# A change to a kernel

A Trainium2 kernel in raw Bass. Each change is traced through the code before it is run; then its result is given, and at the end why.

## The inputs

The reference program's inputs, by name, type and shape:

~~~text
x: float32 [6250, 256]
src: int32 [100000]
dst: int32 [100000]
edge_attr_64: float32 [100000, 64]
edge_type_6: int32 [100000]
edge_weight: float32 [100000]
node_type_3: int32 [6250]
L0_gnn_ln_g: float32 [256]
L0_gnn_ln_b: float32 [256]
L0_gnn_Wq: float32 [256, 256]
L0_gnn_bq: float32 [256]
L0_gnn_Wk: float32 [256, 256]
L0_gnn_bk: float32 [256]
L0_gnn_Wv: float32 [256, 256]
L0_gnn_bv: float32 [256]
L0_gnn_Wo: float32 [256, 256]
L0_gnn_bo: float32 [256]
L0_gnn_Wdk: float32 [256, 64]
L0_gnn_bdk: float32 [256]
L0_gnn_Wdv: float32 [256, 64]
L0_gnn_bdv: float32 [256]
L1_gnn_Wk: float32 [3, 256, 256]
L1_gnn_bk: float32 [3, 256]
L1_gnn_Wq: float32 [3, 256, 256]
L1_gnn_bq: float32 [3, 256]
L1_gnn_Wv: float32 [3, 256, 256]
L1_gnn_bv: float32 [3, 256]
L1_gnn_Wa: float32 [3, 256, 256]
L1_gnn_ba: float32 [3, 256]
L1_gnn_rel_pri: float32 [6, 4]
L1_gnn_rel_att: float32 [6, 4, 64, 64]
L1_gnn_rel_msg: float32 [6, 4, 64, 64]
L1_gnn_skip: float32 [3]
L1_gnn_ln_g: float32 [3, 256]
L1_gnn_ln_b: float32 [3, 256]
~~~

## The kernel

This version passes the check below. Parts that the changes do not touch are left out, as marked.

~~~python
from contextlib import ExitStack
import numpy as np
import concourse.bass as bass
from concourse import mybir
F32 = mybir.dt.float32
F32R = mybir.dt.float32r
BF16 = mybir.dt.bfloat16
I32 = mybir.dt.int32
ALU = mybir.AluOpType
ACT = mybir.ActivationFunctionType
AX = mybir.AxisListType.X
ds = bass.ds
P = 128
N, E, D, R = 6250, 100000, 256, 64
TYPES, RELS, HEADS = 3, 6, 4
DK = D // HEADS
HALF = D // P
EPS = 1e-5
CUTOFF = 5.0
SUB = 21
SEG = SUB * RELS
PER_GROUP = 6
GROUP = SUB * PER_GROUP
GROUPS = -(-N // GROUP)
SUBS = GROUPS * PER_GROUP
NP = GROUPS * GROUP
MINI = 16
MINIS = E // MINI
PER_PART = 800
EP = P * PER_PART
REAL_PARTS = E // PER_PART
T0, T1 = 4, 3
CH0, CH1 = T0 * P, T1 * P
U = 8
# ... lines 35 to 37 left out
PARTS = 3
Q_ROW = PARTS * D + 2
SUB_ROWS, SUB_COLS = 100, 3
# ... lines 41 to 44 left out
    def slot(self, depth):
        return self.off % depth
# ... lines 47 to 57 left out
def wait(eng, sem, item, lag=0, per=1, extra=0):
    value = item.count(lag, per, extra)
    if not (isinstance(value, int) and value <= 0):
        eng.wait_ge(sem, value)
def hold(eng, held, sem, value):
    eng.wait_ge(sem, value)
    eng.sem_inc(held, 1)
def wait_slot(eng, sems, item, dmas=1):
    eng.wait_ge(sems[item.slot(item.unroll)], item.round() * (16 * dmas))
# ... lines 67 to 85 left out
def run_chunks(eng, steps, stages):
    most = max(lag for lag, _ in stages)
    for s in range(2 * U):
        for lag, f in stages:
            if s >= lag:
                f(Item(s // U, s % U - lag, U))
    with eng.Fori(2, steps) as i:
        for u in range(U):
            for lag, f in stages:
                f(Item(i, u - lag, U))
    for e in range(most):
        for lag, f in stages:
            if e < lag:
                f(Item(steps, e - lag, U))
def halves(ap):
    return ap.rearrange("(c p) n -> p c n", p=P)
def build(nc, x, rec, edge_feat_t, node_type, w0, out):
    with ExitStack() as top:
        def sem(name):
            return nc.alloc_semaphore(name=name)
        def sems(name, n):
            return [sem(f"{name}{k}") for k in range(n)]
        def keep(name, shape, dt=F32):
            return top.enter_context(nc.sbuf_tensor(name, shape, dt))
        def dram(name, shape, dt=F32):
# ... lines 111 to 118 stand in the diff
        agg_d = dram("agg0_table", [(GROUPS + 1) * GROUP, D])
        x1_d, h1_d = dram("x1", [NP, D]), dram("h1", [NP, D])
        kv1_d = dram("kv1_table", [NP, 2 * D])
        qrel_d = dram("q_by_relation", [NP * RELS, D])
        acc_d = dram("acc1_table", [(SUBS + 1) * SEG, HEADS * (DK + 1)])
        ident = keep("ident", [P, P])
# ... lines 125 to 130 left out
        before = nc.snapshot_sems()
# ... lines 132 to 136 left out
        c.update(w1=w1, w1_loaded=w1_loaded)
        edges_0(nc, c)
        nc.clear_and_free_semaphores(nc.allocated_since(before))
        nc.all_engine_barrier()
        nodes_1(nc, c)
        edges_1(nc, c)
        nodes_out(nc, c)
# ... lines 144 to 149 stand in the diff
        rec_in = sb("rec_in", [P, PER_PART, 4], I32)
        rec_out = sb("rec_out", [P, PER_PART, 4])
        key = sb("key", [P, PER_PART])
# ... lines 153 to 207 stand in the diff
                def link(ins):
                    ins.then_inc(link_sem, 1)
                    links[0] += 1
                    dve.wait_ge(link_sem, links[0])
                dve.memset(half_pi[:], float(np.pi) / 2).then_inc(filled, 1)
# ... lines 213 to 215 left out
                for table, fill in ((c["lo0"], MINIS), (c["lo1"], MINIS), (c["n0"], 1), (c["n1"], 1)):
                    link(dve.memset(table, fill))
                dve.wait_ge(loaded, 16)
# ... lines 219 to 228 stand in the diff
                dve.tensor_copy(rec_out[:, :, 2], key[:])
                dve.wait_ge(cosine_ready, 1)
# ... lines 231 to 252 stand in the diff
                dve.tensor_reduce(lo0_f[:], lo_f.rearrange("o (g j) -> o g j", j=PER_GROUP), AX, ALU.min)
                link(dve.tensor_reduce(hi0_f[:], hi_f[:].rearrange("o (g j) -> o g j", j=PER_GROUP), AX, ALU.max))
                dve.tensor_copy(c["lo0"][:, 0:GROUPS], lo0_f[:])
                link(dve.tensor_tensor(hi0_f[:], hi0_f[:], lo0_f[:], ALU.subtract))
                m0, m1 = CH0 // MINI, CH1 // MINI
                a0, a1 = c["n0"][:, 0:GROUPS], c["n1"][:, 0:SUBS]
                link(dve.tensor_scalar(a0, hi0_f[:], float(m0 - 1), None, ALU.add))
                link(dve.tensor_scalar(a0, a0, m0.bit_length() - 1, None, ALU.arith_shift_right))
# ... lines 261 to 270 left out
def nodes_0(nc, c):
    sem, sems = c["sem"], c["sems"]
    w0 = c["w0"]
    UN = 4
    with ExitStack() as ctx:
        def sb(name, shape, dt=F32):
            return ctx.enter_context(nc.sbuf_tensor(name, shape, dt))
        def ps(name, shape):
            return ctx.enter_context(nc.psum_tensor(name, shape, F32))
# ... lines 280 to 291 left out
        kv = [sb(f"kv0{k}", [GROUP, 2 * D]) for k in range(4)]
# ... lines 293 to 313 left out
        held = sem("node0_held")
        with nc.Block() as block:
            @block.sync
            def _(sp):
# ... lines 318 to 325 left out
                def store_kv(it):
                    k = it.slot(4)
                    wait(sp, kv_ready, it)
                    sp.dma_start(c["kv0_d"][ds(it.index * GROUP, GROUP), :], kv[k][:]).then_inc(kv_stored[k], 16)
# ... lines 330 to 343 left out
            def _(pool):
                pool.wait_ge(w_loaded, 80)
                def residual(it):
                    k = it.slot(4)
                    wait(pool, h_ready, it)
                    if not (isinstance(it.i, int) and it.index < UN):
                        pool.wait_ge(xh_stored[k], it.round(0) * 16)
                    pool.tensor_tensor(xhs[k][:], xs[k][:], hs[k][:], ALU.add).then_inc(xh_sum, 1)
                    wait(pool, xh_sum, it)
                    pool.tensor_tensor(xhs[k][:], xhs[k][:], b_o[0:GROUP, :], ALU.add).then_inc(xh_ready, 1)
                def last_part(it):
                    k = it.slot(4)
                    wait(pool, q_second, it)
                    pool.tensor_tensor(q_parts[k][0:GROUP, 2 * D:3 * D], q_rest[k][:], q_parts[k][0:GROUP, D:2 * D],
                                       ALU.subtract).then_inc(q_last, 1)
                run_stages(pool, GROUPS, ((2, residual), (8, last_part)), UN)
            @block.scalar
            def _(act):
                act.wait_ge(w_loaded, 80)
                def root(a):
                    def f(it):
                        k = it.slot(4)
                        wait(act, mean_ready[a], it)
                        wait(act, shift_ready[a], it, 4)
                        act.activation(std[a][k][:], mv[a][k][:, 1:2], ACT.Sqrt,
                                       bias=c["eps"][0:GROUP, :]).then_inc(std_ready[a], 1)
# ... lines 370 to 403 left out
            def _(dve):
# ... lines 405 to 414 left out
                    def f(it):
                        k = it.slot(4)
                        if a == 0:
                            wait_slot(dve, x_loaded, it)
                        else:
                            wait(dve, h_ready, it)
                        dve.bn_stats(stat[a][k][:], src[k][:]).then_inc(stat_ready[a], 1)
                    return f
                def moments(a):
                    def f(it):
                        k = it.slot(4)
                        wait(dve, stat_ready[a], it)
                        dve.sem_inc(held, 1)
                        wait(dve, shift_ready[a], it, 4)
                        dve.sem_inc(held, 1)
                        dve.bn_aggr(mv[a][k][:], stat[a][k][:]).then_inc(mean_ready[a], 1)
                    return f
                def inverse(a):
                    def f(it):
                        k = it.slot(4)
                        wait(dve, std_ready[a], it)
                        wait(dve, h_ready if a == 0 else xn_ready, it, 4)
                        dve.reciprocal(rstd[a][k][:], std[a][k][:]).then_inc(rstd_ready[a], 1)
                    return f
                def offset(a):
                    def f(it):
                        k = it.slot(4)
                        wait(dve, rstd_ready[a], it)
                        dve.scalar_tensor_tensor(shift[a][k][:], mv[a][k][:, 0:1], -1.0, rstd[a][k][:],
                                                 ALU.mult, ALU.mult).then_inc(shift_ready[a], 1)
# ... lines 445 to 464 left out
            def _(pe):
                pe.wait_ge(w_loaded, 80)
                def turn(it):
                    k = it.slot(4)
                    wait(pe, xn_ready, it)
                    wait(pe, xnT_ready, it, 2, per=HALF)
                    for j in range(HALF):
                        ins = pe.transpose(xnT_p[k % 2][:, j, :], xn[k][:, j * P:(j + 1) * P],
                                           c["ident"][0:GROUP, 0:GROUP])
                    ins.then_inc(xnT_turned, 1)
                def project(it):
                    k = it.slot(4)
                    wait(pe, xnT_ready, it, per=HALF)
                    wait(pe, q_ready, it, 2)
                    wait(pe, kv_ready, it, 2)
                    for j in range(HALF):
                        pe.matmul(q_p[k % 2][:], xnT[k][:, j, :], w_qkv[:, j, 0:D], start=j == 0, stop=j == HALF - 1)
                    for j in range(HALF):
                        ins = pe.matmul(kv_p[k % 2][:], xnT[k][:, j, :], w_qkv[:, j, D:3 * D],
                                        start=j == 0, stop=j == HALF - 1)
                    ins.then_inc(qkv_summed, 1)
                run_stages(pe, GROUPS, ((4, turn), (5, project)), UN)
def edges_0(nc, c):
    sem, sems = c["sem"], c["sems"]
    w0 = c["w0"]
    with ExitStack() as ctx:
        def sb(name, shape, dt=F32):
            return ctx.enter_context(nc.sbuf_tensor(name, shape, dt))
        def ps(name, shape, dt=F32):
            return ctx.enter_context(nc.psum_tensor(name, shape, dt))
        PAIR = T0 // 2
        TILE_ORDER = tuple(h * PAIR + t for t in range(PAIR) for h in range(2))
        BIAS_REST = 32
# ... lines 498 to 502 left out
        rec = [sb(f"rec{k}", [P, T0, 4]) for k in range(U)]
        feat = [sb(f"feat{k}", [P, PAIR, P]) for k in range(U)]
        lead = [sb(f"feat_lead{k}", [P, PAIR, P], F32R) for k in range(2)]
        rest = [sb(f"feat_rest{k}", [P, PAIR, P], F32R) for k in range(2)]
        q_blk = [sb(f"q_blk{k}", [P, Q_ROW], BF16) for k in range(U)]
        keep = [sb(f"keep{k}", [GROUP, 1]) for k in range(U)]
        kv = [sb(f"kv{k}", [P, T0, 2 * D]) for k in range(U)]
# ... lines 510 to 525 left out
        lead_ready, rest_ready = sem("feat_lead_ready"), sem("feat_rest_ready")
        loaded, gathered = sems("edge0_loaded", U), sems("kv0_gathered", U)
        keep_ready, hot_ready, hot_w_ready = sem("keep_ready"), sem("hot_ready"), sem("hot_weighted")
        hotT_turned, hotT_ready = sem("hotT_turned"), sem("hotT_ready")
        gates_summed, gates_ready = sem("gates_summed"), sem("gates_ready")
        qe_ready, qk_ready, attn_ready = sem("qe_ready"), sem("qk_ready"), sem("attn_ready")
        attn_act_ready, weight_ready = sem("attn_act_ready"), sem("weight_ready")
        msg_ready, msg_summed, total_ready = sem("msg_ready"), sem("msg_summed"), sem("total_ready")
        stored, held = sem("total_stored"), sem("edge0_held")
        LOADS = 3
        def first_of(s):
            return q_blk[s][:, PARTS * D:Q_ROW].bitcast(F32)
        with nc.Block() as block:
            @block.sync
            def _(sp):
                sp.wait_ge(filled, 1)
                for h in range(2):
                    sp.dma_start(w_raw[h * R:(h + 1) * R, :], w0["w_edge"]).then_inc(w_loaded, 16)
                    for row in (h * R, h * R + BIAS_REST):
                        sp.dma_start(b_raw[row:row + 1, :], w0["b_edge"]).then_inc(w_loaded, 16)
                steps = chunk_steps(sp, c["steps0"])
                blk, k_in, first, n, at, quad, row, done = (
# ... lines 548 to 551 left out
                def load(it):
# ... lines 553 to 560 left out
                    col = sp.snap(quad, min_val=0, max_val=(EP - CH0) // T0)
# ... lines 562 to 564 left out
                    sp.sem_inc(held, 1)
                    sp.dma_start(rec[k][:], c["rec_d"][ds(edge, CH0), :].rearrange("(p t) f -> p t f", t=T0)
                                 ).then_inc(loaded[k], 16)
                    sp.dma_start(feat[k][:], c["edge_feat_t"][:, :, ds(col, P)]).then_inc(loaded[k], 16)
                    sp.dma_start(q_blk[k][:], c["q0_d"][ds(node * P, P), :]).then_inc(loaded[k], 16)
# ... lines 570 to 582 left out
                def store(it):
# ... lines 584 to 586 left out
                    sp.sem_inc(held, 1)
                    wait(sp, stored, it, 1, per=16)
                    sp.sem_inc(held, 1)
                    sp.dma_start(c["agg_d"][ds(b * GROUP, GROUP), :], total[k][:]).then_inc(stored, 16)
                run_chunks(sp, steps, ((0, load), (5, store)))
                sp.wait_ge(stored, Item(steps, -1, U).count(per=16))
                sp.sem_inc(held, 1)
                sp.wait_ge(c["w1_loaded"], 16 * len(c["w1"]))
# ... lines 595 to 622 stand in the diff
                def split_lead(it):
                    k, s = it.slot(2), it.slot(U)
                    wait_slot(act, loaded, it, LOADS)
                    wait(act, gates_summed, it, 2, per=T0)
                    act.copy(lead[k][:], feat[s][:]).then_inc(lead_ready, 1)
                def hot_out(it):
# ... lines 629 to 632 left out
                def attn_silu(it):
                    k = it.slot(2)
                    wait(act, attn_ready, it)
                    wait(act, weight_ready, it, 2)
                    act.activation(attn_act[k][:], attn[k][:], ACT.Silu).then_inc(attn_act_ready, 1)
                def gates_silu(half):
                    def f(it):
# ... lines 640 to 645 stand in the diff
                            act.activation(gates[k][:, t, :], gates_p[t][:], ACT.Silu).then_inc(gates_ready, 1)
                    return f
                def weigh_hot(it):
                    k = it.slot(2)
                    wait(act, weight_ready, it)
                    wait(act, msg_summed, it, 2)
                    for t in range(T0):
# ... lines 653 to 660 stand in the diff
                dve.memset(ones[:], 1.0).then_inc(filled, 1)
                for k in range(U):
                    dve.memset(total[k][:], 0.0).then_inc(filled, 1)
                dve.wait_ge(filled, U + 2)
                dve.tensor_copy(ones_r[:], ones[:])
                dve.tensor_copy(ident16[:], c["ident"][:])
# ... lines 667 to 671 left out
                dve.tensor_tensor(w_rest[:], w_raw[:], w_lead[:], ALU.subtract).then_inc(w_ready, 1)
                for h in range(2):
                    row = slice(h * R + BIAS_REST, h * R + BIAS_REST + 1)
                    dve.tensor_tensor(b_rows[row, :], b_raw[row, :], b_lead[row, :], ALU.subtract).then_inc(w_ready, 1)
                steps = chunk_steps(dve, c["steps0"])
                def one_hot(it):
                    s = it.slot(U)
                    wait_slot(dve, loaded, it, LOADS)
                    wait(dve, hot_w_ready, it, 4)
                    dve.scalar_tensor_tensor(hot[it.slot(4)][:],
                                             c["iota"][:].rearrange("p (o n) -> p o n", o=1).to_broadcast([P, T0, GROUP]),
                                             first_of(s), rec[s][:, :, 1:2].to_broadcast([P, T0, GROUP]),
                                             ALU.add, ALU.is_equal).then_inc(hot_ready, 1)
                def same_block(it):
# ... lines 686 to 688 left out
                    dve.tensor_tensor(keep[s][:], first_of(s)[0:GROUP], first_of(last)[0:GROUP],
                                      ALU.is_equal).then_inc(keep_ready, 1)
                def q_times_k(it):
                    k, s = it.slot(2), it.slot(U)
# ... lines 693 to 698 stand in the diff
                    dve.sem_inc(held, 1)
                    wait(dve, qk_ready, it)
                    dve.sem_inc(held, 1)
                    for t in range(T0):
                        ins = dve.tensor_tensor_reduce(qk[k][:, t, :], qk[k][:, t, :], gates[k][:, t, 0:D], 1.0, 0.0,
                                                       ALU.mult, ALU.add, attn[k][:, t:t + 1])
                    ins.then_inc(attn_ready, 1)
                def add_total(it):
# ... lines 707 to 709 left out
                    wait(dve, stored, it, U, per=16)
                    wait(dve, total_ready, it, 1)
                    dve.scalar_tensor_tensor(total[s][:], total[it.prev().slot(U)][:], keep[s][:],
                                             sum_p[:, k, :], ALU.mult, ALU.add).then_inc(total_ready, 1)
                def weights(it):
                    k, s = it.slot(2), it.slot(U)
                    wait(dve, attn_act_ready, it)
                    wait(dve, hot_w_ready, it, 2)
                    dve.tensor_tensor(weight[k][:], attn_act[k][:], rec[s][:, :, 3], ALU.mult).then_inc(weight_ready, 1)
# ... lines 719 to 728 stand in the diff
                steps = chunk_steps(pe, c["steps0"])
                def turn(it):
                    wait(pe, hot_ready, it)
                    wait(pe, hotT_ready, it, 1)
                    for t in range(T0):
                        ins = pe.transpose(hotT_p[:, t, :], hot[it.slot(4)][:, t, :], ident16[:])
                    ins.then_inc(hotT_turned, 1)
                def edge_gates(it):
                    k = it.slot(2)
                    wait(pe, rest_ready, it)
                    for pair in range(PAIR):
                        for at in (2 * pair, 2 * pair + 1):
                            if not (isinstance(it.i, int) and it.index == 0):
                                pe.wait_ge(gates_ready, it.count(2, T0, at + 1))
# ... lines 743 to 749 left out
                        for t, rows in tiles:
                            pe.matmul(gates_p[t][:], rest[k][rows, pair, :], w_lead[rows, :],
                                      start=False, stop=True).then_inc(gates_summed, 1)
                def q_of_edges(it):
                    k, s = it.slot(2), it.slot(U)
                    wait(pe, hotT_ready, it)
                    wait(pe, qk_ready, it, 1)
# ... lines 757 to 761 left out
                def sum_messages(it):
                    k = it.slot(2)
                    wait(pe, hot_w_ready, it)
                    wait(pe, msg_ready, it)
# ... lines 766 to 771 left out
def nodes_1(nc, c):
    sem, sems = c["sem"], c["sems"]
    w0 = c["w0"]
    UN = 4
    KINDS = TYPES * HALF
    with ExitStack() as ctx:
        def sb(name, shape, dt=F32):
            return ctx.enter_context(nc.sbuf_tensor(name, shape, dt))
        def ps(name, shape):
            return ctx.enter_context(nc.psum_tensor(name, shape, F32))
        w_o, w_raw, a_raw, prior = (c["w1"][name] for name in ("w_o", "w_kvq1", "a_rel", "prior"))
# ... lines 783 to 801 left out
        kv = [sb(f"kv1{k}", [GROUP, 2 * D]) for k in range(4)]
# ... lines 803 to 815 left out
        loaded, bias_got = sems("node1_loaded", UN), sems("b_kvq_gathered", UN)
# ... lines 817 to 825 left out
        held = sem("node1_held")
        LOADS = 4
        with nc.Block() as block:
            @block.sync
            def _(sp):
                def load(it):
# ... lines 832 to 834 left out
                    sp.sem_inc(held, 1)
# ... lines 836 to 869 left out
            def _(pool):
                def gather(it):
                    k = it.slot(4)
                    wait_slot(pool, loaded, it, LOADS)
                    pool.sem_inc(held, 1)
                    wait(pool, q_ready, it, 4)
                    pool.sem_inc(held, 1)
                    pool.indirect_dma_start(bias[k][:], None, w0["b_kvq1"],
                                            bass.IndirectOffsetOnAxis(ap=kind_col[k][:], axis=0)
                                            ).then_inc(bias_got[k], 16)
                run_stages(pool, GROUPS, ((1, gather),), UN)
            @block.scalar
            def _(act):
# ... lines 883 to 922 left out
            def _(dve):
# ... lines 924 to 999 left out
            def _(pe):
# ... lines 1001 to 1021 left out
                def project(it):
# ... lines 1023 to 1026 left out
                    def sum_parts(dst, cols):
                        for a in range(KINDS):
                            lead, rest = (x[k][:, a // HALF, a % HALF, :] for x in (hT_lead, hT_rest))
# ... lines 1030 to 1058 left out
def edges_1(nc, c):
    sem, sems = c["sem"], c["sems"]
    w0 = c["w0"]
    with ExitStack() as ctx:
        def sb(name, shape, dt=F32):
            return ctx.enter_context(nc.sbuf_tensor(name, shape, dt))
        def ps(name, shape, dt=F32):
            return ctx.enter_context(nc.psum_tensor(name, shape, dt))
        spread_head = sb("spread_head", [HEADS * PARTS, HEADS, SEG], BF16)
        identity = sb("ident_bf16", [P, P], BF16)
        rec = [sb(f"rec1{k}", [P, T1, 4]) for k in range(U)]
# ... lines 1070 to 1072 left out
        kv = [sb(f"kv1c{k}", [P, T1, 2 * D]) for k in range(U)]
# ... lines 1074 to 1080 left out
        rest = [[sb(f"score_rest{k}{j}", [P, T1, HEADS]) for j in range(PARTS - 1)] for k in range(2)]
        parts = [sb(f"score_parts{k}", [P, T1, PARTS, HEADS], BF16) for k in range(2)]
        partsT = [sb(f"score_partsT{k}", [PARTS * HEADS, CH1], BF16) for k in range(2)]
        junk = [sb(f"masked_scores{k}", [SEG, HEADS, CH1]) for k in range(2)]
# ... lines 1085 to 1100 left out
        loaded, gathered = sems("edge1_loaded", U), sems("kv1_gathered", U)
        dist_ready, mask_ready, local_ready, hot_ready, hotT_ready = sem("dist1"), sem("mask1"), sem("local1"), sem("hot1"), sem("hotT1")
        qe_ready, qk_ready, score_ready = sem("qe1"), sem("qk1"), sem("score1")
# ... lines 1104 to 1109 left out
        stored, held = sem("acc_stored"), sem("edge1_held")
        LOADS = 4
# ... lines 1112 to 1172 left out
                def gather(it):
                    k = it.slot(U)
                    wait_slot(pool, loaded, it, LOADS)
                    pool.sem_inc(held, 1)
                    wait(pool, wv_ready, it, U)
                    pool.sem_inc(held, 1)
                    for t in range(T1):
                        pool.indirect_dma_start(
                            kv[k][:, t, :], None, c["kv1_d"],
                            bass.IndirectOffsetOnAxis(ap=rec[k][:, t, 0:1].bitcast(I32), axis=0)
                        ).then_inc(gathered[k], 16)
# ... lines 1184 to 1238 left out
                dve.tensor_copy(identity[:], c["ident"][:]).then_inc(filled, 1)
# ... lines 1240 to 1259 left out
                    def f(it):
                        k = it.slot(2)
                        if j == 0:
                            wait(dve, score_ready, it)
                            wait(dve, partsT_turned, it, 2)
                        else:
                            dve.wait_ge(split_ready, it.count(1, 4, 2 * j))
                        src = score[it.slot(4)] if j == 0 else rest[k][j - 1]
                        dve.tensor_copy(parts[k][:, :, j, :], src[:]).then_inc(split_ready, 1)
                    return f
                def rest_part(j):
                    def f(it):
                        k = it.slot(2)
                        dve.wait_ge(split_ready, it.count(1, 4, 2 * j + 1))
                        src = score[it.slot(4)] if j == 0 else rest[k][j - 1]
                        if j == 0:
                            dve.tensor_tensor(rest[k][0][:], src[:], parts[k][:, :, j, :],
                                              ALU.subtract).then_inc(split_ready, 1)
                        else:
                            dve.tensor_tensor(parts[k][:, :, j + 1, :], src[:], parts[k][:, :, j, :],
                                              ALU.subtract).then_inc(split_ready, 1)
                    return f
                def maxima(h):
                    def f(it):
                        k, s = it.slot(2), it.slot(U)
                        if h == 0:
                            wait(dve, spread_ready, it)
                            dve.sem_inc(held, 1)
                            wait(dve, mask_ready, it)
                            dve.sem_inc(held, 1)
                            wait(dve, top_ready, it, 2, per=HEADS)
                            dve.sem_inc(held, 1)
                            wait(dve, peak_ready, it, U)
                            dve.sem_inc(held, 1)
                        dve.tensor_tensor_reduce(junk[k][:, h, :], score_p[:, h, :], mask[it.slot(4)][:], 1.0, -BIG,
                                                 ALU.add, ALU.max, top[s][:, h:h + 1]).then_inc(top_ready, 1)
# ... lines 1296 to 1382 left out
def nodes_out(nc, c):
    sem, sems = c["sem"], c["sems"]
    w0 = c["w0"]
    UN = 8
    with ExitStack() as ctx:
        def sb(name, shape, dt=F32):
            return ctx.enter_context(nc.sbuf_tensor(name, shape, dt))
        def ps(name, shape):
            return ctx.enter_context(nc.psum_tensor(name, shape, F32))
# ... lines 1392 to 1432 left out
        loaded, typed_got = sems("out_loaded", UN), sems("typed_gathered", UN)
# ... lines 1434 to 1443 left out
        stored, held = sems("out_stored", UN), sem("out_held")
        LOADS, WEIGHTS = 5, 4
# ... lines 1446 to 1453 left out
        with nc.Block() as block:
            @block.sync
            def _(sp):
# ... lines 1457 to 1484 left out
            def _(pool):
                def gather(it):
                    k = it.slot(UN)
                    wait_slot(pool, loaded, it, LOADS)
                    pool.sem_inc(held, 1)
                    wait(pool, affine_ready, it, UN)
                    pool.sem_inc(held, 1)
                    pool.indirect_dma_start(typed[k][:], None, w0["typed"],
                                            bass.IndirectOffsetOnAxis(ap=kind_col[k][:], axis=0)
                                            ).then_inc(typed_got[k], 16)
                    wait(pool, res_ready, it, UN)
                    pool.tensor_tensor(xh[k][:], x1[k][:], h1[k][:], ALU.add).then_inc(xh_ready, 1)
# ... lines 1497 to 1517 left out
            def _(act):
# ... lines 1519 to 1542 left out
            def _(dve):
# ... lines 1544 to 1621 left out
                def variance(it):
# ... lines 1623 to 1626 left out
                    dve.sem_inc(held, 1)
# ... lines 1628 to 1633 left out
                def shifts(it):
                    k = it.slot(UN)
                    wait(dve, rstd_ready, it)
                    dve.scalar_tensor_tensor(shift[k][:], mv[k][:, 0:1], -1.0, rstd[k][:],
                                             ALU.mult, ALU.mult).then_inc(shift_ready, 1)
                def finish(it):
# ... lines 1640 to 1644 left out
                    dve.scalar_tensor_tensor(res[k][:], normed[k][:], count[k][:, 1:2], xh[k][:],
                                             ALU.mult, ALU.add).then_inc(res_ready, 1)
# ... lines 1647 to 1650 left out
            def _(pe):
                pe.wait_ge(w_loaded, 16 * WEIGHTS)
                pe.wait_ge(filled, 1)
                def turn(it):
# ... lines 1655 to 1661 left out
                    for pair in range(PAIRS):
                        if pair == 0:
                            wait(pe, meanT_act, it, 1, per=2)
# ... lines 1665 to 1674 left out
                def relate(it):
                    k = it.slot(2)
                    wait(pe, meanT_act, it, per=2)
# ... lines 1678 to 1694 left out
def device_arrays(a):
    def f(name):
        return np.ascontiguousarray(a[name])
# ... lines 1698 to 1701 left out
    rec = np.empty((EP, 4), np.int32)
# ... lines 1703 to 1707 left out
    prior = np.empty((P, HALF, RELS), np.float32)
# ... lines 1709 to 1721 left out
    return {
        "x": padded(f("x"), NP),
        "rec": rec,
        "edge_feat_t": np.ascontiguousarray(
            padded(f("edge_attr_64"), EP).reshape(EP // T0, 2, T0 // 2, R).transpose(1, 3, 2, 0)).reshape(
                2 * R, T0 // 2, EP // T0),
        "node_type": padded(f("node_type_3").astype(np.int32, copy=False), NP)[None, :],
        "w_qkv": np.concatenate([f("L0_gnn_Wq").T, f("L0_gnn_Wk").T, f("L0_gnn_Wv").T], 1),
        "b_qkv": np.concatenate([f("L0_gnn_bq"), f("L0_gnn_bk"), f("L0_gnn_bv")])[None, :],
        "b_o": f("L0_gnn_bo")[None, :],
        "gamma_t": np.ascontiguousarray(f("L0_gnn_ln_g").reshape(HALF, P).T),
        "beta_t": np.ascontiguousarray(f("L0_gnn_ln_b").reshape(HALF, P).T),
        "w_edge": np.concatenate([f("L0_gnn_Wdk").T, f("L0_gnn_Wdv").T], 1),
# ... lines 1735 to 1740 stand in the diff
        "b_kvq1": np.concatenate([f("L1_gnn_bk"), f("L1_gnn_bv"), f("L1_gnn_bq")], 1),
        "a_rel": a_rel,
        "m_rel": m_rel,
        "prior": prior,
        "par1": par1.reshape(2 * P, 3 * SUBS),
        "spread_head": spread_head.reshape(PARTS * HEADS, HEADS, SEG).astype(mybir.dt.np(BF16)),
# ... lines 1747 to 1764 left out
~~~

## The check

Each version is built for the chip and then run in the instruction-level simulator with its race detector on. The run must end, and the outputs must be finite and agree with the reference within bounds. A version can fail by a data race, a semaphore race, a deadlock, NaN or inf, wrong values, a read of memory that it has not written, or a refusal by the build. The simulator fills memory that was never written with NaN and refuses most reads of bytes that still belong to an earlier tile.

## Change 1, to the kernel above

~~~diff
--- before.py
+++ after.py
@@ -111,8 +111,7 @@
             return nc.dram_tensor(name, shape, dt, kind="Internal").ap()
         rec_d = dram("edge_records", [EP, 4])
         key_d = dram("segment_keys", [1, EP])
-        span_d = dram("mini_spans", [2, MINIS])
-        range_d = dram("block_ranges", [2, SUBS])
+        reach_d = dram("mini_reach", [2 * REAL_PARTS, PER_PART // MINI])
         q0_d = dram("q0_table", [GROUPS * P, Q_ROW], BF16)
         kv0_d = dram("kv0_table", [NP, 2 * D])
         xh_d = dram("x_plus_h", [NP, D])
@@ -144,6 +143,7 @@
 def prepare(nc, c):
     sem = c["sem"]
     w0 = c["w0"]
+    ROW = PER_PART // MINI
     with ExitStack() as ctx:
         def sb(name, shape, dt=F32):
             return ctx.enter_context(nc.sbuf_tensor(name, shape, dt))
@@ -153,55 +153,82 @@
         clip = sb("clip", [P, PER_PART])
         cosine = sb("cosine", [P, PER_PART])
         half_pi = sb("half_pi", [P, 1])
-        span = sb("span", [REAL_PARTS, 2, PER_PART // MINI])
-        span_all = sb("span_all", [SUB_ROWS, 2, MINIS])
+        span = sb("span", [REAL_PARTS, 2, ROW])
+        inner = sb("inner", [REAL_PARTS, 2, ROW])
+        order = sb("order", [REAL_PARTS, 2, REAL_PARTS])
+        ends = sb("ends", [P, 2, REAL_PARTS])
+        carry = sb("carry", [REAL_PARTS, 2])
+        junk = sb("junk", [P, 2, REAL_PARTS])
+        reach = sb("reach", [REAL_PARTS, 2, ROW])
+        outer = sb("outer", [P, 2, REAL_PARTS])
         begin = sb("begin", [SUB_ROWS, SUB_COLS])
         end = sb("end", [SUB_ROWS, SUB_COLS])
-        reach = sb("reach", [SUB_ROWS, MINIS])
-        junk = sb("junk", [SUB_ROWS, MINIS])
+        full = sb("full", [SUB_ROWS, 2, SUB_COLS])
+        row_of = sb("row_of", [SUB_ROWS, 2, SUB_COLS], I32)
+        fine = sb("fine", [SUB_ROWS, 2, SUB_COLS, ROW])
+        partial = sb("partial", [SUB_ROWS, 2, SUB_COLS])
         edge_range = sb("edge_range", [SUB_ROWS, 2, SUB_COLS])
         row = sb("row", [1, 2, SUBS])
         lo_f, hi_f, len_f = row[:, 0, :], sb("hi_f", [1, SUBS]), sb("len_f", [1, SUBS])
         lo0_f, hi0_f = sb("lo0_f", [1, GROUPS]), sb("hi0_f", [1, GROUPS])
         total = sb("total", [1, 2])
         total_i = sb("total_i", [1, 2], I32)
+        ends_p = ctx.enter_context(nc.psum_tensor("ends_p", [P, 2, REAL_PARTS], F32))
+        row_p = [ctx.enter_context(nc.psum_tensor(f"row_p{a}", [1, SUBS], F32)) for a in range(2)]
         loaded, consts_loaded = sem("prep_loaded"), sem("prep_consts")
         filled = sem("prep_filled")
         clipped, cosine_ready = sem("prep_clipped"), sem("prep_cosine")
-        span_ready, span_stored, span_back = sem("span_ready"), sem("span_stored"), sem("span_back")
+        inner_ready, ends_spread = sem("inner_ready"), sem("ends_spread")
+        reach_ready, reach_stored = sem("reach_ready"), sem("reach_stored")
+        rows_ready, fine_got = sem("rows_ready"), sem("fine_got")
         rec_ready, stored = sem("rec_ready"), sem("prep_stored")
-        range_ready, range_stored, row_back = sem("range_ready"), sem("range_stored"), sem("row_back")
+        range_ready, range_turned = sem("range_ready"), sem("range_turned")
         link_sem = sem("prep_chain")
         with nc.Block() as block:
             @block.sync
             def _(sp):
                 sp.dma_start(rec_in[:], c["rec"].rearrange("(p t) f -> p t f", p=P)).then_inc(loaded, 16)
+                sp.dma_start(c["ident"][:], w0["ident"]).then_inc(consts_loaded, 16)
+                sp.dma_start(order[:], w0["order"]).then_inc(consts_loaded, 16)
                 sp.dma_start(begin[:], w0["begin"]).then_inc(consts_loaded, 16)
-                sp.dma_start(c["ident"][:], w0["ident"]).then_inc(consts_loaded, 16)
                 sp.dma_start(c["iota"][:], w0["iota"].to_broadcast([P, GROUP])).then_inc(consts_loaded, 16)
-                sp.wait_ge(span_ready, 2)
-                sp.dma_start(c["span_d"].rearrange("a (p m) -> p a m", p=REAL_PARTS),
-                             span[:]).then_inc(span_stored, 16)
-                sp.wait_ge(span_stored, 16)
-                sp.dma_start(span_all[:], c["span_d"].rearrange("a (o n) -> o a n", o=1)
-                             .to_broadcast([SUB_ROWS, 2, MINIS])).then_inc(span_back, 16)
+                sp.wait_ge(reach_ready, 2)
+                sp.dma_start(c["reach_d"].rearrange("(a p) m -> p a m", p=REAL_PARTS),
+                             reach[:]).then_inc(reach_stored, 16)
                 sp.wait_ge(rec_ready, 1)
                 sp.dma_start(c["rec_d"].rearrange("(p t) f -> p t f", p=P), rec_out[:]).then_inc(stored, 16)
                 sp.dma_start(c["key_d"].rearrange("o (p t) -> (o p) t", p=P), key[:]).then_inc(stored, 16)
-                sp.wait_ge(range_ready, SUB_COLS)
-                with nc.allow_non_contiguous_dma(reason="a few hundred single numbers"):
-                    sp.dma_start(c["range_d"].rearrange("a (q p) -> p a q", p=SUB_ROWS),
-                                 edge_range[:]).then_inc(range_stored, 16)
-                sp.wait_ge(range_stored, 16)
-                sp.dma_start(row[:], c["range_d"].rearrange("(o a) n -> o a n", o=1)).then_inc(row_back, 16)
-                sp.wait_ge(row_back, 16)
                 sp.wait_ge(stored, 32)
+            @block.gpsimd
+            def _(pool):
+                pool.wait_ge(rows_ready, 2)
+                pool.wait_ge(reach_stored, 16)
+                for a in range(2):
+                    for col in range(SUB_COLS):
+                        pool.indirect_dma_start(
+                            fine[:, a, col, :], None, c["reach_d"],
+                            bass.IndirectOffsetOnAxis(ap=row_of[:, a, col:col + 1], axis=0)).then_inc(fine_got, 16)
             @block.scalar
             def _(act):
                 act.wait_ge(clipped, 1)
                 act.wait_ge(filled, 1)
                 act.activation(cosine[:], clip[:], ACT.Sin, bias=half_pi[:],
                                scale=-float(np.pi) / CUTOFF).then_inc(cosine_ready, 1)
+            @block.tensor
+            def _(pe):
+                pe.wait_ge(consts_loaded, 64)
+                pe.wait_ge(inner_ready, 2)
+                for a in range(2):
+                    ins = pe.matmul(ends_p[:, a, :], inner[:, a, ROW - 1:ROW].to_broadcast([REAL_PARTS, P]),
+                                    c["ident"][0:REAL_PARTS, 0:REAL_PARTS], start=True, stop=True)
+                ins.then_inc(ends_spread, 1)
+                pe.wait_ge(range_ready, 1)
+                for a in range(2):
+                    for col in range(SUB_COLS):
+                        ins = pe.matmul(row_p[a][:, col * SUB_ROWS:(col + 1) * SUB_ROWS],
+                                        edge_range[:, a, col:col + 1], c["ident"][0:SUB_ROWS, 0:SUB_ROWS],
+                                        start=True, stop=True)
+                ins.then_inc(range_turned, 1)
             @block.vector
             def _(dve):
                 links = [0]
@@ -219,10 +246,37 @@
                 dst, src, kind = rec_in[:, :, 1], rec_in[:, :, 0], rec_in[:, :, 2]
                 weight = rec_in[:, :, 3].bitcast(F32)
                 minis = rec_in[0:REAL_PARTS, :, 1].rearrange("p (m e) -> p m e", e=MINI)
-                dve.tensor_reduce(span[:, 0, :], minis, AX, ALU.max).then_inc(span_ready, 1)
-                dve.tensor_reduce(span[:, 1, :], minis, AX, ALU.min).then_inc(span_ready, 1)
+                dve.tensor_reduce(span[:, 0, :], minis, AX, ALU.max)
+                link(dve.tensor_reduce(span[:, 1, ::-1], minis, AX, ALU.min))
+                dve.tensor_tensor_scan(inner[:, 0, :], span[:, 0, :], span[:, 0, :], -1.0,
+                                       ALU.max, ALU.max).then_inc(inner_ready, 1)
+                dve.tensor_tensor_scan(inner[:, 1, :], span[:, 1, :], span[:, 1, :], 1e9,
+                                       ALU.min, ALU.min).then_inc(inner_ready, 1)
                 link(dve.scalar_tensor_tensor(clip[:], weight, -1.0, weight, ALU.mult, ALU.max))
                 dve.tensor_scalar(clip[:], clip[:], CUTOFF, None, ALU.min).then_inc(clipped, 1)
+                dve.wait_ge(consts_loaded, 64)
+                dve.wait_ge(ends_spread, 1)
+                link(dve.tensor_copy(ends[:], ends_p[:]))
+                dve.tensor_tensor_reduce(junk[0:REAL_PARTS, 0, :], ends[0:REAL_PARTS, 0, :], order[:, 0, :], 1.0, -1.0,
+                                         ALU.add, ALU.max, carry[:, 0:1])
+                link(dve.tensor_tensor_reduce(junk[0:REAL_PARTS, 1, :], ends[0:REAL_PARTS, 1, :], order[:, 1, :], 1.0,
+                                              1e9, ALU.add, ALU.min, carry[:, 1:2]))
+                dve.tensor_scalar(reach[:, 0, :], inner[:, 0, :], carry[:, 0:1], None, ALU.max).then_inc(reach_ready, 1)
+                dve.tensor_scalar(reach[:, 1, :], inner[:, 1, :], carry[:, 1:2], None, ALU.min).then_inc(reach_ready, 1)
+                link(dve.tensor_scalar(end[:], begin[:], float(SUB), None, ALU.add))
+                dve.tensor_tensor_scan(outer[:, 0, :], ends[:, 0, :], ends[:, 0, :], -1.0, ALU.max, ALU.max)
+                back = ends[:, 1, ::-1]
+                link(dve.tensor_tensor_scan(outer[:, 1, :], back, back, 1e9, ALU.min, ALU.min))
+                for a, bound, op in ((0, begin, ALU.is_lt), (1, end, ALU.is_ge)):
+                    for col in range(SUB_COLS):
+                        link(dve.tensor_scalar(junk[0:SUB_ROWS, 0, :], outer[0:SUB_ROWS, a, :], bound[:, col:col + 1], 0.0,
+                                               op, ALU.add, accum_out=full[:, a, col:col + 1]))
+                dve.tensor_scalar(row_of[:, 0, :], full[:, 0, :], float(REAL_PARTS - 1), None,
+                                  ALU.min).then_inc(rows_ready, 1)
+                link(dve.tensor_scalar(edge_range[:, 1, :], full[:, 1, :], -1.0, float(2 * REAL_PARTS - 1),
+                                       ALU.mult, ALU.add))
+                dve.tensor_scalar(row_of[:, 1, :], edge_range[:, 1, :], float(REAL_PARTS), None,
+                                  ALU.max).then_inc(rows_ready, 1)
                 dve.tensor_copy(rec_out[:, :, 0].bitcast(I32), src)
                 dve.tensor_copy(rec_out[:, :, 1], dst)
                 link(dve.scalar_tensor_tensor(key[:], dst, float(RELS), kind, ALU.mult, ALU.add))
@@ -231,22 +285,17 @@
                 link(dve.tensor_scalar(cosine[:], cosine[:], 0.5, 0.5, ALU.mult, ALU.add))
                 dve.scalar_tensor_tensor(rec_out[:, :, 3], weight, CUTOFF, cosine[:],
                                          ALU.is_lt, ALU.mult).then_inc(rec_ready, 1)
-                dve.wait_ge(consts_loaded, 48)
-                link(dve.tensor_scalar(end[:], begin[:], float(SUB), None, ALU.add))
-                dve.wait_ge(span_back, 16)
-                link(dve.tensor_tensor_scan(reach[:], span_all[:, 0, :], span_all[:, 0, :], -1.0, ALU.max, ALU.max))
-                for col in range(SUB_COLS):
-                    ins = dve.tensor_scalar(junk[:], reach[:], begin[:, col:col + 1], 0.0, ALU.is_lt, ALU.add,
-                                            accum_out=edge_range[:, 0, col:col + 1])
-                    link(ins)
-                back = span_all[:, 1, ::-1]
-                link(dve.tensor_tensor_scan(reach[:], back, back, 1e9, ALU.min, ALU.min))
-                for col in range(SUB_COLS):
-                    ins = dve.tensor_scalar(junk[:], reach[:], end[:, col:col + 1], 0.0, ALU.is_ge, ALU.add,
-                                            accum_out=edge_range[:, 1, col:col + 1])
-                    ins.then_inc(range_ready, 1)
-                    dve.wait_ge(range_ready, col + 1)
-                dve.wait_ge(row_back, 16)
+                dve.wait_ge(fine_got, 16 * 2 * SUB_COLS)
+                for a, bound, op in ((0, begin, ALU.is_lt), (1, end, ALU.is_ge)):
+                    for col in range(SUB_COLS):
+                        link(dve.tensor_scalar(junk[0:SUB_ROWS, 0, 0:ROW], fine[:, a, col, :], bound[:, col:col + 1], 0.0,
+                                               op, ALU.add, accum_out=partial[:, a, col:col + 1]))
+                link(dve.scalar_tensor_tensor(partial[:], full[:], float(ROW), partial[:], ALU.mult, ALU.add))
+                dve.tensor_scalar(edge_range[:], partial[:], float(MINIS), None, ALU.min).then_inc(range_ready, 1)
+                dve.wait_ge(range_turned, 1)
+                dve.tensor_copy(row[:, 0, :], row_p[0][:])
+                dve.tensor_copy(row[:, 1, :], row_p[1][:]).then_inc(range_ready, 1)
+                dve.wait_ge(range_ready, 2)
                 link(dve.tensor_scalar(hi_f[:], row[:, 1, :], -1.0, float(MINIS), ALU.mult, ALU.add))
                 link(dve.tensor_tensor(len_f[:], hi_f[:], lo_f, ALU.subtract))
                 dve.tensor_copy(c["lo1"][:, 0:SUBS], lo_f)
@@ -595,28 +644,20 @@
             @block.gpsimd
             def _(pool):
                 steps = chunk_steps(pool, c["steps0"])
-                def gather(ts):
-                    def f(it):
-                        k = it.slot(U)
-                        if ts[0] == 0:
-                            wait_slot(pool, loaded, it, LOADS)
-                            pool.sem_inc(held, 1)
-                            wait(pool, msg_ready, it, U)
-                            pool.sem_inc(held, 1)
-                        for t in ts:
-                            pool.indirect_dma_start(
-                                kv[k][:, t, :], None, c["kv0_d"],
-                                bass.IndirectOffsetOnAxis(ap=rec[k][:, t, 0:1].bitcast(I32), axis=0)
-                            ).then_inc(gathered[k], 16)
-                    return f
-                def split_rest(it):
-                    k, s = it.slot(2), it.slot(U)
-                    wait(pool, lead_ready, it)
+                def gather(it):
+                    k = it.slot(U)
+                    wait_slot(pool, loaded, it, LOADS)
                     pool.sem_inc(held, 1)
-                    wait(pool, gates_summed, it, 2, per=T0)
+                    wait(pool, qk_ready, it, U)
                     pool.sem_inc(held, 1)
-                    pool.tensor_tensor(rest[k][:], feat[s][:], lead[k][:], ALU.subtract).then_inc(rest_ready, 1)
-                run_chunks(pool, steps, ((0, gather((0, 1))), (1, split_rest), (0, gather((2, 3)))))
+                    wait(pool, msg_ready, it, U)
+                    pool.sem_inc(held, 1)
+                    for t in range(T0):
+                        pool.indirect_dma_start(
+                            kv[k][:, t, :], None, c["kv0_d"],
+                            bass.IndirectOffsetOnAxis(ap=rec[k][:, t, 0:1].bitcast(I32), axis=0)
+                        ).then_inc(gathered[k], 16)
+                run_chunks(pool, steps, ((0, gather),))
             @block.scalar
             def _(act):
                 steps = chunk_steps(act, c["steps0"])
@@ -640,6 +681,7 @@
                         k = it.slot(2)
                         if half == 0:
                             wait(act, msg_ready, it, 2)
+                            wait(act, attn_ready, it, 2)
                         for at in (2 * half, 2 * half + 1):
                             t = TILE_ORDER[at]
                             act.wait_ge(gates_summed, it.count(1, T0, at + 1))
@@ -653,8 +695,8 @@
                         ins = act.activation(hot_w[k][:, t, :], hot[it.slot(4)][:, t, :], ACT.Copy,
                                              scale=weight[k][:, t:t + 1])
                     ins.then_inc(hot_w_ready, 1)
-                run_chunks(act, steps, ((1, hot_out), (1, gates_silu(0)), (0, split_lead), (2, attn_silu),
-                                        (1, gates_silu(1)), (2, weigh_hot)))
+                run_chunks(act, steps, ((1, hot_out), (0, split_lead), (2, attn_silu), (1, gates_silu(1)),
+                                        (2, weigh_hot), (0, gates_silu(0))))
             @block.vector
             def _(dve):
                 dve.memset(b_raw[:], 0.0).then_inc(filled, 1)
@@ -693,6 +735,11 @@
                     wait(dve, qe_ready, it)
                     wait_slot(dve, gathered, it, T0)
                     dve.tensor_tensor(qk[k][:], qe_p[:], kv[s][:, :, 0:D], ALU.mult).then_inc(qk_ready, 1)
+                def split_rest(it):
+                    k, s = it.slot(2), it.slot(U)
+                    wait(dve, lead_ready, it)
+                    wait(dve, gates_summed, it, 2, per=T0)
+                    dve.tensor_tensor(rest[k][:], feat[s][:], lead[k][:], ALU.subtract).then_inc(rest_ready, 1)
                 def scores(it):
                     k = it.slot(2)
                     wait(dve, gates_ready, it, per=T0)
@@ -719,10 +766,15 @@
                 def messages(it):
                     k, s = it.slot(2), it.slot(U)
                     wait(dve, msg_summed, it, 2)
+                    dve.sem_inc(held, 1)
+                    wait_slot(dve, gathered, it, T0)
+                    dve.sem_inc(held, 1)
+                    wait(dve, gates_ready, it, per=T0)
+                    dve.sem_inc(held, 1)
                     dve.tensor_tensor(msg[k][:], kv[s][:, :, D:2 * D], gates[k][:, :, D:2 * D],
                                       ALU.mult).then_inc(msg_ready, 1)
-                run_chunks(dve, steps, ((0, one_hot), (2, q_times_k), (2, scores), (2, messages), (2, weights),
-                                        (0, same_block), (3, add_total)))
+                run_chunks(dve, steps, ((2, q_times_k), (2, messages), (2, scores), (0, one_hot), (0, same_block),
+                                        (0, split_rest), (2, weights), (3, add_total)))
             @block.tensor
             def _(pe):
                 pe.wait_ge(w_ready, 3)
@@ -1735,6 +1787,9 @@
         "b_edge": np.concatenate([f("L0_gnn_bdk"), f("L0_gnn_bdv")])[None, :],
         "ident": np.eye(P, dtype=np.float32),
         "iota": np.arange(GROUP, dtype=np.float32)[None, :],
+        "order": np.ascontiguousarray(np.stack([np.where(np.tri(REAL_PARTS, k=-1) > 0, 0.0, -1e9),
+                                                np.where(np.tri(REAL_PARTS, k=-1).T > 0, 0.0, 1e9)],
+                                               1).astype(np.float32)),
         "begin": np.ascontiguousarray((SUB * np.arange(SUBS, dtype=np.float32)).reshape(SUB_COLS, SUB_ROWS).T),
         "w_o": f("L0_gnn_Wo").T,
         "w_kvq1": np.concatenate([f("L1_gnn_Wk"), f("L1_gnn_Wv"), f("L1_gnn_Wq")], 2).reshape(TYPES * D, 3 * D),
~~~

### Trace

1. Hunks in order.
- DRAM: `span_d`, `range_d` go; `reach_d` [250, 50] comes.
- `prepare`, buffers: `ROW` = 50; `span_all` goes; `inner`, `order`, `ends`, `carry`, `outer`, `full`, `row_of`, `fine`, `partial` come; PSUM `ends_p`, `row_p[0..1]`; new semaphores.
- `prepare`, queues: SP loads `order` and stores `reach`; Pool does six row gathers; PE does eight matmuls.
- `prepare`, DVE: two-level prefix max and suffix min, then counts.
- `edges_0` Pool: one `gather` of four DMAs with an added `qk_ready` wait; `split_rest` leaves.
- `edges_0` ACT: an `attn_ready` wait; `gates_silu(0)` moves to lag 0, last.
- `edges_0` DVE: `split_rest` arrives, `messages` gains waits and precedes `scores`, `one_hot` moves later.
- `device_arrays`: `order`.

2. Constants: GROUPS = 50, SUBS = 300, MINIS = 6250, REAL_PARTS = 125, 125·50 = 6250. `consts_loaded` gets four DMAs (`ident`, `order`, `begin`, `iota`), so 64; PE and DVE both wait 64. `ends_p` takes 1000 bytes per partition and each `row_p` 1200, so each fits one 2 KiB bank. SBUF demand falls: `span_all` alone was 50,000 bytes per partition, and the old `reach` and `junk` 25,000 each.

3. Is `inner` complete before PE reads it? `link(dve.tensor_reduce(span[:, 1, ::-1], ...))` makes DVE wait for both spans, the earlier one preceding it in the FIFO. The scans then raise `inner_ready` to 2, and PE waits for 2. The reversed write makes `inner[:, 1, :]` a suffix minimum in reverse order, with the row minimum at index 49. DVE's later read of `inner` follows `ends_spread`, which follows that wait.

4. The first matmul has K = 125, M = 128, N = 125: `ends_p[m, a, n]` = sum over k of inner[k]·I[k, n] = inner[n], on all 128 partitions. The operands are fp32 in SBUF and the output is PSUM. Both matmuls start groups in one bank. Does the second destroy the first's result? The Trainium skill's PSUM page says that the first-matmul flag clears bits over the bank and leaves data; neither result is accumulated onto again. Safe.

5. `order[p, 0, j]` is 0 for j < p and -1e9 otherwise; `order[p, 1, j]` is 0 for j > p and 1e9 otherwise. `carry` is thus the maximum over earlier rows (floor -1) and the minimum over later rows. `reach` row p is the global prefix maximum; row 125 + p the reversed suffix minimum. `link` on the second reduce orders both carries before `reach`.

6. Counting for `begin`: `full` counts rows whose running maximum is below it. With full = 37, row 37 is gathered, and 37·50 + partial is the former count. With full = 125, row 124 is gathered, partial = 50, giving 6300, and `float(MINIS), None, ALU.min` cuts it to 6250. With full = 0, row 0 supplies the count. For `end`, the row is 249 - full, clamped at 125: full = 0 gives 249, full = 124 gives 125, full = 125 gives 124 and then 125. Every index lies in 0..249, and the counts match the old scans.

7. Gather order: Pool waits `rows_ready` 2 and `reach_stored` 16, so offsets and DRAM rows are there. Six DMAs add 96 and DVE waits 16·2·3 = 96, the full total, so no partial DMA count can satisfy it. SP reaches the `reach` store without needing anything from Pool. `edge_range[:, 1, :]` is a temporary read before the final write, with linked instructions between. `junk` reuse is linked each time.

8. Last transfer: `range_ready` 1 releases PE; lhsT [100, 1] against ident [100, 100] gives [1, 100] at columns col·100, the order of `begin`. DVE waits `range_turned`, copies both rows, raises `range_ready` to 2 and waits for it. PE's wait of 1 was already passed, so no extra increment can satisfy it early. `prepare` closes.

9. `edges_0`, `kv` reuse: `gather` for item 8 takes slot 0 and waits for `qk_ready` and `msg_ready` of item 0, the two readers of both halves of `kv`. `gathered[k]` rises 64 per round, and `wait_slot(..., T0)` wants 64·round. `messages` has its own copy of that wait.

10. `gates` reuse: two buffers. Item s is first written by `gates_silu(0)`, now after `msg_ready` and `attn_ready` of s - 2. These are both readers, whichever comes first on DVE. `gates_silu(1)` of s follows a step later on ACT. Are `gates_ready` numbers still in order? Step s issues silu(1) of s - 1, then silu(0) of s: 4(s-1)+3, +4, then 4s+1, +2. In order, and matching `it.count(2, T0, at + 1)` on PE.

11. `lead` and `rest`: `split_lead` of s waits for all four `gates_summed` of s - 2, which needs `rest` of s - 2, so both readers of `lead` are done. `split_rest` waits `lead_ready` and the same `gates_summed`. The operands are all SBUF, with F32R output; DVE already forms `w_rest` by `tensor_tensor` subtraction. Legal.

12. Is there a cycle? DVE step s: q_times_k(s-2), messages(s-2), scores(s-2), one_hot(s), same_block(s), split_rest(s), weights(s-2), add_total(s-3). ACT step s: hot_out(s-1), split_lead(s), attn_silu(s-2), silu1(s-1), weigh_hot(s-2), silu0(s). split_rest(s) needs split_lead(s), which stands before attn_silu(s-2). weights(s-2) needs attn_silu(s-2), which needs scores(s-2), earlier on DVE. weigh_hot(s-2) needs weights(s-2). silu0(s) needs edge_gates(s), which needs split_rest(s). Between ACT and DVE this runs forward.

13. First trips: step 0 is one_hot(0), split_lead(0), split_rest(0) and silu0(0), which needs edge_gates(0). Step 1 does hot_out(0), split_lead(1), silu1(0), silu0(1). Step 2 has q_times_k(0), whose q_of_edges(0) needs hot_out(0) of ACT step 1. In a middle step, s = 20, messages(18) needs silu1(18), done in ACT step 19. In the epilogue silu0 and split_rest have lag 0 and drop out, and lag-1 silu1 finishes the last item. Counts close.

14. PE is the third party and its `run_chunks` line is left out. The new order needs edge_gates(i-1) before turn(i), because hot_out(i-1) now follows silu0(i-1); it also needs q_of_edges(i-2) before turn(i), and edge_gates(i) before q_of_edges(i). Both gates and turn at lag 0 with q_of_edges at lag 1 would satisfy all three. A PE list with edge_gates a lag behind turn and after it in the step would not. The printed lines do not settle it.
For sum_messages, messages(i-2) needs item i-4. The old add_total(i-4), ahead of scores(i-2), already required that before the second half of edge_gates(i), so that part closes.

15. Other reuse: `load`'s waits are left out, so the guard on `feat` is not visible; a wait on `rest_ready` would be unaffected by which engine raises it. `one_hot` still waits `hot_w_ready` of s - 4 for its four slots.

16. Weighing: no printed line shows a fault. The remaining risk is a deadlock through the unseen PE stage order, then the unseen `load` waits. The riskiest new access is `gates_silu(0)` writing `gates[k]` a step earlier; `wait(act, attn_ready, it, 2)` beside the `msg_ready` wait closes it. The forecast is a pass.

Verdict before the run: it passes the check (chance of passing: 69 in 100).

### Result

The version passed the check. It also gave the right result on a Trainium2 chip.

## Why change 1 passed

A near version failed with a data race:

~~~text
RaceCondition: Single-core race (core 0)
READ(gates0) without proper synchronization with prior op WRITE(gates0) which is Activation instruction #407, but this READ is only synchronized with Activation instructions through #406.
Prior Instruction I-3955 : ACT Activation wait:S[gates_summed]>=3 out=[dt.float32@gates0_set+512:[[2048, 128], [1, 512]]] in=[dt.float32@gates_p1_set:[[512, 128], [1, 512]], 0, 1, 0] func=ActivationFunctionType.Silu  update:S[gates_ready]++1
[cut]
~~~

From that version to this one:

~~~diff
--- before.py
+++ after.py
@@ -767,4 +767,9 @@
                     k, s = it.slot(2), it.slot(U)
                     wait(dve, msg_summed, it, 2)
+                    dve.sem_inc(held, 1)
+                    wait_slot(dve, gathered, it, T0)
+                    dve.sem_inc(held, 1)
+                    wait(dve, gates_ready, it, per=T0)
+                    dve.sem_inc(held, 1)
                     dve.tensor_tensor(msg[k][:], kv[s][:, :, D:2 * D], gates[k][:, :, D:2 * D],
                                       ALU.mult).then_inc(msg_ready, 1)
~~~

It could most easily have broken where `messages` moves ahead of `scores` in the DVE list `(2, q_times_k), (2, messages), (2, scores)`. In the earlier kernel, `scores` stood first and its `wait(dve, gates_ready, it, per=T0)` covered both reads of `gates[k]`, because VectorE is strict FIFO (skill pages). Now `messages` needs its own `wait(dve, gates_ready, it, per=T0)`, and this version has it.

The near version lacks that line. Its message names the write: #407, a Silu from `gates_p1` into `gates0`, waiting for `gates_summed` >= 3. With `TILE_ORDER` = (0, 2, 1, 3), tile 1 is position 2, so this is the first write of `gates_silu(1)` for item 0. The reader is not named; likely it is `messages` of item 0, since the differing lines stand there. #406 is likely `split_lead` of item 1, just ahead of that Silu on ACT; DVE knows of it through `split_rest`, which waits for `lead_ready`.

The added `gathered` wait is not what cures this: `q_times_k` of the same item already waits for it earlier on DVE. The rule comes from the code and the message: a DVE read of all four tiles of `gates[k]`, as in `messages`, must follow a wait that covers all four Silu writes. The near version on a chip: not run.

The trace in hindsight. Step 10 closes the overwrite of `gates` through `attn_ready` and `msg_ready`, and steps 12 and 13 show the new order running forward. Step 13 says "messages(18) needs silu1(18)" but uses it only against a deadlock. No step sets out that `messages` lost the cover of `scores` and that its own `gates_ready` wait replaces it. Step 16 calls `gates_silu(0)` the riskiest access; the near run shows the read in `messages` as a place that breaks.

Step 14 rested on the left-out PE stage list and step 15 on the left-out waits of `load`. The pass settles both for the version that passed: no deadlock and no reported race on `feat`.

To carry over. When stages on one engine are reordered, list the waits that the formerly earlier stage performed for the later one, and check that the stage now first waits for every write it reads.
